# A change to a kernel

A Trainium2 kernel in raw Bass. Each change is traced through the code before it is run; then its result is given, and at the end why.

## The inputs

From the reference program:

~~~python
kernel_name = 'mk_early_fusion_embed_d1_tok_img768_r4_3b362c'
~~~

The reference program's inputs, by name, type and shape:

~~~text
x: float32 [8, 3, 128, 128]
x_txt: int32 [8, 128]
itok_BS_0_4999: int32 [8, 128]
mask_BS_i0_1: int32 [8, 128]
pos_BS: int32 [8, 128]
L0_tok_patch_w: float32 [192, 3, 16, 16]
L0_tok_patch_b: float32 [192]
L0_tok_ln_g: float32 [192]
L0_tok_ln_b: float32 [192]
L0_tok_qkv_w: float32 [192, 576]
L0_tok_qkv_b: float32 [576]
L0_tok_proj_w: float32 [192, 192]
L0_tok_proj_b: float32 [192]
L0_tok_ff1_w: float32 [192, 768]
L0_tok_ff1_b: float32 [768]
L0_tok_ff2_w: float32 [768, 192]
L0_tok_ff2_b: float32 [192]
L0_txt_word_table: float32 [30522, 192]
L0_txt_domain_table: float32 [1250, 128]
L0_txt_pos_table: float32 [128, 192]
L0_txt_type_table: float32 [2, 192]
L0_txt_proj_w: float32 [192, 128]
L0_txt_proj_b: float32 [192]
L0_txt_ln_gamma: float32 [192]
L0_txt_ln_beta: float32 [192]
L0_attn_ln1_g: float32 [192]
L0_attn_ln1_b: float32 [192]
L0_attn_attn_qkv_w: float32 [192, 576]
L0_attn_attn_qkv_b: float32 [576]
L0_attn_attn_proj_w: float32 [192, 192]
L0_attn_attn_proj_b: float32 [192]
L0_attn_ssm_qkv_w: float32 [192, 576]
L0_attn_ssm_qkv_b: float32 [576]
L0_attn_ssm_out_w: float32 [192, 192]
L0_attn_ssm_out_b: float32 [192]
L0_attn_ssm_ln_g: float32 [192]
L0_attn_ssm_ln_b: float32 [192]
L0_attn_out_w: float32 [192, 192]
L0_attn_out_b: float32 [192]
L0_attn_mlp_w1: float32 [192, 768]
L0_attn_mlp_b1: float32 [768]
L0_attn_mlp_w2: float32 [768, 192]
L0_attn_mlp_b2: float32 [192]
L0_attn_lnm_g: float32 [192]
L0_attn_lnm_b: float32 [192]
L0_ffn_gate_w: float32 [16, 192]
L0_ffn_shared_wg: float32 [2, 192, 768]
L0_ffn_shared_wu: float32 [2, 192, 768]
L0_ffn_shared_wd: float32 [2, 768, 192]
L0_ffn_wg: float32 [16, 192, 768]
L0_ffn_wu: float32 [16, 192, 768]
L0_ffn_wd: float32 [16, 768, 192]
~~~

## The kernel

This version passes the check below. Parts that the changes do not touch are left out, as marked.

~~~python
import numpy as np
import concourse.bass as bass
from concourse import mybir
from contextlib import ExitStack
F32 = mybir.dt.float32
I32 = mybir.dt.int32
U32 = mybir.dt.uint32
ALU = mybir.AluOpType
ACT = mybir.ActivationFunctionType
AX = mybir.AxisListType
B = 8
IMG = 64
TXT = 128
L = IMG + TXT
D = 192
DM = 128
DR = D - DM
REST = (slice(DR, DM), slice(0, DR))
FF = 768
FM = FF // 128
NH, DH = 12, 16
HG = NH // 4
NI = B * IMG
IT = NI // 128
PAIRS = B // 2
PT = 2 * L
TP = PT // 128
NT = PAIRS * TP
NTOK = B * L
E_R, E_S = 16, 2
NE = E_R + E_S
TOPK = 2
RT = (TOPK * NTOK + E_R * 127) // 128
NEG = -10000.0
WINDOW = 64
CH = L // 3
SQ = 5 * CH
HS = 32
UNITS = 6
GROUPS = PAIRS * HG
# ... lines 41 to 46 stand in the diff
DOWN_BANKS = (7, 5, 6)
CHUNKS = ((0, 0), (1, 0), (0, 1), (1, 1), (0, 2), (1, 2))
EARLY = 4
COLS = {}
_c = 0
for _name, _n in [("tok_ln_g", 2), ("tok_ln_b", 2), ("tok_ff1_b", FM), ("tok_ff2_b", 2), ("tok_q_b", HG),
                  ("tok_k_b", HG), ("tok_v_b", 2), ("tok_proj_b", 2), ("ln1_g", 2), ("ln1_b", 2), ("q_b", 3), ("k_b", 3),
                  ("attn_proj_b", 2), ("ssm_ln_g", 2), ("ssm_ln_b", 2),
                  ("lnm_g", 2), ("lnm_b", 2), ("mlp_b1", FM), ("iota", 1), ("kind", 1)]:
    COLS[_name] = _c
    _c += _n
NCOL = _c
ROWS = {}
_c = 0
for _name, _n in [("patch_b", D), ("out_b", D)]:
    ROWS[_name] = _c
    _c += _n
NROW = _c
def build(nc, a, out):
    ctx = ExitStack()
    with ctx:
        def sb(name, shape, dt=F32):
            return ctx.enter_context(nc.sbuf_tensor(name, shape, dt))
        def sem(name):
            return ctx.enter_context(nc.semaphore(name))
        ident = sb("ident", [128, 128])
        ones = sb("ones", [1, 512])
        cols = sb("cols", [128, NCOL])
        rows = sb("rows", [1, NROW])
        keep = sb("keep", [128, SQ], I32)
        causal = sb("causal", [128, L])
        rank = sb("rank", [128, NT, E_R])
        w_qk = sb("w_qk", [128, 3, 3, 128])
        w_v = sb("w_v", [128, 3, 2 * D])
        w_so = sb("w_so", [128, 3, D])
        w_out = sb("w_out", [128, 3, D])
        w_pt = sb("w_pt", [128, 2, D])
        w_po = sb("w_po", [128, 3, D])
        w_m1 = sb("w_m1", [128, 3, 3, 128])
        b_v = sb("b_v", [128, 2 * D])
        b_so = sb("b_so", [128, D])
        b_m2 = sb("b_m2", [128, D])
        parity = sb("parity", [128, 4])
        q_be = sb("q_be", [128, 3])
        phi_b = sb("phi_b", [128, 6])
        const_b = sb("const_b", [128, 2])
        const_all = sb("const_all", [128, 2, 128])
        const = sb("const", [128, D])
        eps_sum = sb("eps_sum", [128, 24])
        w_m2 = sb("w_m2", [128, FM, D])
        w_gate = sb("w_gate", [128, 2, E_R])
        minus_half = sb("minus_half", [128, 4])
        zeros = sb("zeros", [128, D])
        carrier = sb("carrier", [128, 1])
        carrier_p = sb("carrier_p", [128, 1])
        carrier_a = sb("carrier_a", [128, 16])
        h_sb = sb("h_sb", [128, IT + B, D])
        acc = sb("acc", [128, NT, D])
        X = sb("X", [128, 2, NTOK])
        chosen = sb("chosen", [128, TOPK, NT, E_R])
        weight = sb("weight", [128, TOPK, NT])
        earlier = sb("earlier", [128, 128])
        ones_sq = sb("ones_sq", [128, 128])
        steps = sb("steps", [128, NT])
        tile_no = sb("tile_no", [1, RT])
        st = sb("st", [128, TP, 6])
        st_in = sb("st_in", [128, IT + B, 6])
        mv_in = sb("mv_in", [128, IT + B, 2])
        ve_in = sb("ve_in", [128, IT + B])
        rs_in = sb("rs_in", [128, IT + B])
        mv = sb("mv", [128, 4, 2])
        ve = sb("ve", [128, 4])
        rs = sb("rs", [128, 4])
        PS = ctx.enter_context(nc.psum_tensor("PS", [128, 8, 512], F32))
        ld_const = sem("ld_const")
        ld_patch = sem("ld_patch")
        ld_tok = sem("ld_tok")
        ld_txt = sem("ld_txt")
        ld_attn = sem("ld_attn")
        ld_moe = sem("ld_moe")
# ... lines 127 to 131 left out
        names = """patch_mm a_ve a_rs a_z a_zT a_x a_ff1 a_h a_ff2 a_y a_mm a_q a_k a_vmm a_v a_pb a_s a_sub a_exp
# ... lines 133 to 143 left out
        S = {n: sem(n) for n in names}
# ... lines 145 to 148 left out
        w_tff2 = tb("w_tff2", [128, FM, D])
# ... lines 150 to 160 left out
        place_hot = tb("place_hot", [128, B, TXT])
# ... lines 162 to 197 left out
        va = tb2("va", [128, 2 * 2 * VB * NH, HS])
# ... lines 199 to 220 left out
        before = tb3("before", [128, NT, E_R])
# ... lines 222 to 289 left out
        def _(sp):
# ... lines 291 to 300 left out
            for dst, name in ((pe_tab, "pe_tab"), (w_tff2, "w_tff2"), (w_tv, "w_tv"), (w_tproj, "w_tproj")):
# ... lines 302 to 346 left out
        def _(pool):
# ... lines 348 to 352 left out
            pool.memset(ones_sq[:, :], 1.0)
# ... lines 354 to 490 left out
        def _(act):
# ... lines 492 to 517 left out
            for i in range(IT):
                act.wait_ge(S["a_sub"], i + 1)
                act.activation(pA[:, i % 2, :, :], pA[:, i % 2, :, :], ACT.Exp).then_inc(S["a_exp"], 1)
# ... lines 521 to 729 left out
        def _(dve):
# ... lines 731 to 762 left out
            dve.tensor_scalar(place_hot[:, :, :].rearrange("p b t -> p (b t)"), place[:, :], col("iota"), None, ALU.is_equal
# ... lines 764 to 1168 left out
        def _(pe):
# ... lines 1170 to 1177 left out
            for _ in range(WARM):
                pe.matmul(PS[:, 7, 0:D], ones_sq[:, :], zeros[:, :], start=True, stop=True)
# ... lines 1180 to 1190 left out
                pe.wait_ge(S["a_z"], i + 1)
                at = slice(128 * i, 128 * i + 128)
                turn_split(PS[:, 4, at], PS[:, 5, at], zA[:, i, :]).then_inc(S["a_zT"], 1)
            def text_terms(k):
                if k < 2:
                    pe.wait_ge(S["t_dc"], k + 1)
                    pe.wait_ge(S["t_hot"], 2)
                    pe.wait_ge(ld_txt, 7 * 16)
                else:
                    pe.wait_ge(S["t_rd"], 2 * k - 2)
                for b in (2 * k, 2 * k + 1):
                    mm = accumulate(PS[:, 6 + k % 2, D * (b % 2):D * (b % 2) + D],
                                    [(domT[:, b, :], w_txt[:, :]), (place_hot[:, b, :], w_pos[:, :]), (kind_hot[:, b, :], w_kind[:, :])])
                mm.then_inc(S["t_pm"], 1)
            def in_pairs(w, k, x, a, b, done):
                pe.matmul(PS[:, a, :], w[:, k, 0, :], x[:, 0, :], start=True, stop=False, skip_group_check=True)
                pe.matmul(PS[:, b, :], w[:, k, 1, :], x[:, 1, :], start=True, stop=False, skip_group_check=True)
                pe.matmul(PS[:, a, :], w[DR:128, k, 2, :], x[DR:128, 1, :], start=False, stop=True, skip_group_check=True
                          ).then_inc(S[done], 1)
                pe.matmul(PS[:, b, :], w[0:DR, k, 2, :], x[0:DR, 0, :], start=False, stop=True, skip_group_check=True
                          ).then_inc(S[done], 1)
            def tok_up(src, base, bank0):
                for k in range(3):
                    if k == 2:
                        pe.wait_ge(S["a_h"], base + 2)
                    in_pairs(w_tff1, k, src, bank0 + 2 * k % 4, bank0 + 2 * k % 4 + 1, "a_ff1")
            pe.wait_ge(ld_tok, 7 * 16)
            pe.wait_ge(S["a_x"], 2)
            tok_up(xT, 0, 0)
            text_terms(0)
            text_terms(1)
            for m in range(FM):
                pe.wait_ge(S["a_h"], m + 1)
                for c in range(2):
                    mm = pe.matmul(PS[:, 4 + c, :], w_tff2[:, m, DR * c:DR * c + 128], h1T[:, m, :], start=(m == 0), stop=(m == FM - 1),
                                   skip_group_check=True)
                    if m == FM - 1:
                        mm.then_inc(S["a_ff2"], 1)
            text_terms(2)
            text_terms(3)
            pe.wait_ge(S["a_y"], 2)
            for g in range(HG):
                if g == 2:
                    pe.wait_ge(S["a_q"], 1)
                    pe.wait_ge(S["a_k"], 1)
                in_pairs(w_tqk, g, y1T, (2 * g) % 4, (2 * g) % 4 + 1, "a_mm")
            for c in range(2):
                pe.matmul(PS[:, 4 + c, HP * 128 - 512:HP * 128 - 511], w_tproj[:, c, :], col("tok_v_b", c), start=True, stop=False,
                          skip_group_check=True)
            for c, rows_c in enumerate(REST):
                pe.matmul(PS[:, 4 + c, HP * 128 - 512:HP * 128 - 511], w_tproj[rows_c, 2, :],
                          cols[rows_c, COLS["tok_v_b"] + 1 - c:COLS["tok_v_b"] + 2 - c],
                          start=False, stop=True, skip_group_check=True).then_inc(S["a_pb"], 1)
            pe.wait_ge(S["t_rd"], B)
            for k in range(2):
                for w in range(4 * k, 4 * k + 4):
                    for half in range(2):
                        mm = accumulate(PS[64 * half:64 * half + 64, 6 + k, 96 * (w % 4):96 * (w % 4) + 96],
                                        [(y1T[:, 0, IMG * w:IMG * w + IMG], w_tv[:, 0, 96 * half:96 * half + 96]),
                                         (y1T[DR:128, 1, IMG * w:IMG * w + IMG], w_tv[DR:128, 1, 96 * half:96 * half + 96])])
                mm.then_inc(S["a_vmm"], 1)
            def img_scores(i):
                if i >= 1:
                    pe.wait_ge(S["a_sub"], i)
                for w in range(2):
                    at = 128 * i + IMG * w
                    for r in range(4):
                        for g in range(HG):
                            mm = pe.matmul(PS[IMG * w:IMG * w + IMG, r, IMG * g:IMG * g + IMG],
                                           tq[32 * r:32 * r + DH, g, at:at + IMG], tk[32 * r:32 * r + DH, g, at:at + IMG],
                                           start=True, stop=True)
                mm.then_inc(S["a_s"], 1)
            def img_turn_outputs(i):
                pe.wait_ge(S["a_on"], i + 1)
                turn_split(PS[:, 7, 256:384], PS[:, 7, 384:512], oA[:, i, :]).then_inc(S["a_oT"], 1)
            pe.wait_ge(S["a_q"], HG)
            pe.wait_ge(S["a_k"], HG)
            img_scores(0)
            pe.wait_ge(S["a_v"], 2)
            pe.wait_ge(S["a_pb"], 3)
# ... lines 1271 to 1279 stand in the diff
                mm.then_inc(S["a_pT"], 1)
                if i >= 1:
                    img_turn_outputs(i - 1)
                    pe.wait_ge(S["a_at"], i)
                pe.wait_ge(S["a_ptc"], i + 1)
                for k in range(HP):
                    for w in range(2):
                        for half in range(2):
                            keys = slice(64 * half, 64 * half + 64)
                            mm = pe.matmul(PS[IMG * w:IMG * w + IMG, 6 + half, (DH + 1) * k:(DH + 1) * (k + 1)],
                                           ptA[keys, k, IMG * w:IMG * w + IMG], tv[keys, 2 * i + w, k, :], start=True, stop=True)
                mm.then_inc(S["a_o"], 1)
            img_turn_outputs(IT - 1)
            pe.wait_ge(S["a_at"], IT)
            for c in range(2):
                pe.matmul(PS[:, 2 + c, :], w_tproj[:, c, :], aTA[:, c, :], start=True, stop=False, skip_group_check=True)
            for c, rows_c in enumerate(REST):
                pe.matmul(PS[:, 2 + c, :], w_tproj[rows_c, 2, :], aTA[rows_c, 1 - c, :], start=False, stop=True, skip_group_check=True
                          ).then_inc(S["a_pj"], 1)
            def turn_text(n):
                pe.wait_ge(S["p_z"], 4 * n + 4)
                if n >= 1:
                    pe.wait_ge(S["p_xn"], n)
                for b in range(4 * n, 4 * n + 4):
                    at = slice(128 * (b % 4), 128 * (b % 4) + 128)
                    mm = turn_split(PS[:, 0, at], PS[:, 1, at], words[:, b, :])
                mm.then_inc(S["p_zT"], 1)
            turn_text(0)
            pe.wait_ge(S["a_x1"], 2)
            tok_up(y1T, FM, 2)
            turn_text(1)
            for i in range(IT):
                if i >= 2:
                    pe.wait_ge(S["h_img"], i - 1)
                at = slice(128 * i, 128 * i + 128)
                for m in range(FM):
                    if i == 0:
                        pe.wait_ge(S["a_h"], FM + m + 1)
                    pe.matmul(PS[:, 6 + i % 2, 0:D], h1T[:, m, at], w_tff2[:, m, :], start=(m == 0), stop=False, skip_group_check=True)
                pe.matmul(PS[:, 6 + i % 2, 0:128], y1T[:, 0, at], ident[:, :], start=False, stop=False, skip_group_check=True)
                pe.matmul(PS[:, 6 + i % 2, 128:D], y1T[DR:128, 1, at], ident[DR:128, DR:128], start=False, stop=True, skip_group_check=True
                          ).then_inc(S["a_hmm"], 1)
            pe.wait_ge(S["p_xn"], 2)
            for i in range(IT):
                if i >= 2:
                    pe.wait_ge(S["p_xn"], 2 + i - 1)
                pe.wait_ge(S["p_z"], B + i + 1)
                turn_split(PS[:, 2 * (i % 2), 0:128], PS[:, 2 * (i % 2) + 1, 0:128], zA[:, i, :]).then_inc(S["p_zT"], 1)
            def project(p, k, banks):
                at = slice(PT * p, PT * p + PT)
                a, b = banks
                pe.matmul(PS[:, a, 0:PT], w_qk[:, k, 0, :], X[:, 0, at], start=True, stop=False, skip_group_check=True)
                pe.matmul(PS[:, b, 0:PT], w_qk[:, k, 1, :], X[:, 1, at], start=True, stop=False, skip_group_check=True)
                pe.matmul(PS[:, a, 0:PT], w_qk[DR:128, k, 2, :], X[DR:128, 1, at], start=False, stop=True, skip_group_check=True
                          ).then_inc(S["pj_mm"], 1)
                pe.matmul(PS[:, b, 0:PT], w_qk[0:DR, k, 2, :], X[0:DR, 0, at], start=False, stop=True, skip_group_check=True
                          ).then_inc(S["pj_mm"], 1)
            def project_values(p, s, banks):
                a, b = banks
                first = PT * p + L * s
                head, tail = slice(first, first + 128), slice(first + CH, first + L)
                pe.matmul(PS[:, a, 0:2 * D], X[:, 0, head], w_v[:, 0, :], start=True, stop=False, skip_group_check=True)
                pe.matmul(PS[:, b, 0:2 * D], X[:, 1, tail], w_v[:, 1, :], start=True, stop=False, skip_group_check=True)
                pe.matmul(PS[:, a, 0:2 * D], X[DR:128, 1, head], w_v[DR:128, 2, :], start=False, stop=True, skip_group_check=True
                          ).then_inc(S["v_mm"], 1)
                pe.matmul(PS[:, b, 0:2 * D], X[0:DR, 0, tail], w_v[0:DR, 2, :], start=False, stop=True, skip_group_check=True
                          ).then_inc(S["v_mm"], 1)
            def sum_values(p):
                pe.wait_ge(S["v_out"], 4 * p + 4)
                pe.wait_ge(S["vi_copy"], 2 * p + 2)
                for s in range(2):
                    at = slice(D * s, D * s + D)
                    pe.matmul(PS[0:1, 7, at], ones_sq[CH:128, 0:1], values_at(p, s, VT, CH, 128), start=True, stop=True)
                    pe.matmul(PS[0:1, 6, at], ones_sq[0:CH, 0:1], values_at(p, s, VI, 0, CH), start=True, stop=True)
                for s in range(2):
                    mm = pe.matmul(PS[CH:CH + 1, 7, D * s:D * s + D], ones_sq[:, 0:1], values_at(p, s, VT), start=True, stop=True)
                mm.then_inc(S["su_mm"], 1)
            def scores(q, j):
                g, odd = divmod(j, 2)
                first = PT * q
# ... lines 1360 to 1698 left out
            for k, w in enumerate((earlier, ones_sq)):
# ... lines 1700 to 1747 left out
def layout(i):
# ... lines 1749 to 1777 left out
    a["w_tff2"] = chunks(i["L0_tok_ff2_w"], 128)
# ... lines 1779 to 1855 left out
~~~

## The check

Each version is built for the chip and then run in the instruction-level simulator with its race detector on. The run must end, and the outputs must be finite and agree with the reference within bounds. A version can fail by a data race, a semaphore race, a deadlock, NaN or inf, wrong values, a read of memory that it has not written, or a refusal by the build. The simulator fills memory that was never written with NaN and refuses most reads of bytes that still belong to an earlier tile.

## Change 1, to the kernel above

~~~diff
--- before.py
+++ after.py
@@ -41,6 +41,7 @@
 HP = NH // 2
 TURNED_HEADS = [4 * (k % HG) + k // HG for k in list(range(0, NH, 2)) + list(range(1, NH, 2))]
 WARM = 18
+SPARE = 6
 VA, V2A, VT, V2T, VI = range(5)
 VB = 5
 UP_BANKS = (5, 6, 7, 5, 6, 7)
@@ -1271,9 +1272,11 @@
             for i in range(IT):
                 if i + 1 < IT:
                     img_scores(i + 1)
-                pe.wait_ge(S["a_exp"], i + 1)
                 if i >= 1:
                     pe.wait_ge(S["a_ptc"], i)
+                for _ in range(SPARE):
+                    pe.matmul(PS[:, 5, 256:256 + D], ones_sq[:, :], w_tff2[:, 0, :], start=True, stop=True)
+                pe.wait_ge(S["a_exp"], i + 1)
                 for k in range(HP):
                     mm = pe.transpose(PS[:, 4 + k // 4, 128 * (k % 4):128 * (k % 4) + 128],
                                       pA[:, i % 2, 2 * k:2 * k + 2, :].rearrange("p h k -> p (h k)"), ident[:, :])
~~~

### Trace

1. The hunks.
 - Hunk 1 adds the constant `SPARE = 6`.
 - Hunk 2, in the `for i in range(IT)` loop on PE, moves `pe.wait_ge(S["a_exp"], i + 1)` below the `a_ptc` wait. Between the two it adds six matmuls reading `ones_sq` and `w_tff2[:, 0, :]` and writing PSUM bank 5, columns 256 to 447. No semaphore is incremented by them.

2. `SPARE` is a new module name. The name printed nearby is `WARM`, and the inner loop variable is `_`, which leaves `i` alone. IT = 8·64/128 = 4, so the loop adds 24 matmuls.

3. Are the operands legal? Stationary `ones_sq[:, :]` is [128, 128] F32 and moving `w_tff2[:, 0, :]` is [128, 192] F32 (D = 192). The output `PS[:, 5, 256:448]` is [128, 192] F32, ending before column 512, so it stays in one 2 KiB bank. The shapes agree: K = 128 on both, M = 128, N = 192. TensorE reads SBUF and writes PSUM, as it must.

4. Are both operands written before the first read? `pool.memset(ones_sq[:, :], 1.0)` fills one; PE already reads all of it in the `WARM` loop, though the wait ahead of that loop is left out. `w_tff2` is loaded by the printed loop on `sp`. PE passes `pe.wait_ge(ld_tok, 7 * 16)` and then reads `w_tff2[:, m, DR * c:DR * c + 128]` for every m and both c; at m = 0 these cover columns 0 to 191. So the very bytes have already been used as weights by PE. Could a later stage have overwritten them? The second pass, `pe.matmul(PS[:, 6 + i % 2, 0:D], h1T[:, m, at], w_tff2[:, m, :], ...)`, comes after this loop on the same queue, so the weights must still be live here and any reuse must wait past that read.

5. Who holds bank 5 at i = 0? Its earlier contents are the turned z, the first ff2 result and the bias columns.
 - The ff2 result: `pe.wait_ge(S["a_y"], 2)` stands before the bias matmuls, which already write bank 5.
 - The bias: HP = 6, so it sits at column 768 − 512 = 256 of banks 4 and 5, exactly the first column the spare matmuls overwrite. Can the value be lost before it is read? The two REST matmuls raise `a_pb` to 2. The loop is entered after `pe.wait_ge(S["a_pb"], 3)`, and the third increment cannot come from those matmuls. It must come from another instruction, naturally the one that takes the bias; its line is left out. This wait stands ahead of the loop and is not moved.

6. Did the `a_exp` wait protect bank 5 as well? Exp works in SBUF `pA`, while the scores it follows occupy banks 0 to 3 (r = 0..3). Spares at i = 0 may run during subtraction or Exp, but these touch other banks. The value outputs use banks 6 and 7, with `pe.wait_ge(S["a_v"], 2)` also ahead. The transposes read `pA`, and `a_exp` i + 1 still stands before them.

7. What of i = 1, 2, 3? Transposes use bank 4 for k = 0..3 and bank 5 columns 0 to 255 for k = 4, 5. The columns are disjoint from the spares, but a collision is by bank × quadrant, as the Trainium skill's page PSUM — Partial Sum Buffer states. The copy to `ptA` reads bank 5. At i = 1 the spares follow `wait_ge(S["a_ptc"], 1)`; at i = 3, `a_ptc` 3. The preceding trip already waited for the same value before reading `ptA`. The next copy waits for transposes raising `a_pT`, which follow the spares on PE. The skill's page on TensorE says matmuls start and complete in program order, so the copy finds the spares finished.

8. Does `start=True` wreck an open group? It clears the bits of bank 5 in all four quadrants. The bias group was closed, and transposes follow as complete writes; no accumulation spans the spares. Unordered writes from different row tiles of one tiling mode into one bank × quadrant would collide, but neighbours of the spares in bank 5 are full 128-row operations, and the 64-row bias matmuls finished before `a_pb` reached 3. `img_scores` uses small row tiles in banks 0 to 3 only.

9. Can the reordered waits deadlock? `a_ptc` i depends on trip i − 1's transposes, already issued. `a_exp` i + 1 depends on `img_scores(i)`, issued a trip earlier. Neither producer needs the spares. Semaphore counts are unchanged.

10. Is the spare result ever read? Printed later PE uses of PSUM begin with `start=True`, and the next bank 5 writes are the transposes. No printed reader takes columns 256 to 447.

11. Weighing: no fault closes as found. The riskiest access is the write to bank 5 column 256 at i = 0, closed by `pe.wait_ge(S["a_pb"], 3)`, with the reader's line unseen as the remaining doubt; `a_ptc` closes the later trips. The forecast is a pass with only added PE time.

Verdict before the run: it passes the check (chance of passing: 93 in 100).

### Result

The version passed the check.

## Why change 1 passed

A near version failed with a data race:

~~~text
RaceCondition: Single-core race (core 0)
READ(place_hot) without proper synchronization with prior op WRITE(va) which is Pool instruction #56, but this READ is only synchronized with Pool instructions through #51.
Prior Instruction I-355 :  PL Memset wait:S[t_pm]>=4 out=[dt.float32@va_set+16:[[7680, 128], [32, 240]]] mode=Const constant=1065353216 
Current Instruction I-3327 :  PE Matmult out=[dt.float32@PS_set+2816:[[4096, 128], [1, 256]]] in=[dt.float32@place_hot_set:[[1024, 128], [1, 256]], dt.float32@ones_sq_set:[[128, 128], [1, 128]]] start_tensor_calc=True stop_tensor_calc=True tile_size=(128, 128) tile_position=(0, 0) 
~~~

From that version to this one:

~~~diff
--- before.py
+++ after.py
@@ -1276,5 +1276,5 @@
                     pe.wait_ge(S["a_ptc"], i)
                 for _ in range(SPARE):
-                    pe.matmul(PS[:, 5, 256:512], ones_sq[:, :], place_hot[:, 0:2, :].rearrange("p b t -> p (b t)"), start=True, stop=True)
+                    pe.matmul(PS[:, 5, 256:256 + D], ones_sq[:, :], w_tff2[:, 0, :], start=True, stop=True)
                 pe.wait_ge(S["a_exp"], i + 1)
                 for k in range(HP):
~~~

The easiest break is the lifetime of the borrowed operand. `w_tff2` is loaded by the loop on `sp`, and PE reads it in the first ff2 pass, after `pe.wait_ge(ld_tok, 7 * 16)`, `tok_up(xT, 0, 0)` and two `text_terms` calls. The second pass, `pe.matmul(PS[:, 6 + i % 2, 0:D], h1T[:, m, at], w_tff2[:, m, :], ...)`, reads it again after this loop, so its bytes must still hold the weights when the spares run.

The near version differs only in the moving operand and the output width. It read `place_hot`, whose last printed PE use is `text_terms(3)`, the fourth increment of `t_pm`. The message shows Pool's memset of `va` waiting for `S[t_pm]>=4` and writing ones, one element in every 32, into bytes that `place_hot` had held, while PE is synchronized with Pool only through #51, not #56. The spares came after that release, so nothing ordered their read with the memset.

The deciding rule comes from the message: a read must be synchronized with the write that takes over its bytes. In the output, column 256 of bank 5 held the bias; `pe.wait_ge(S["a_pb"], 3)` precedes the loop. The third increment's line is left out, so the bias read is likely what raises it. For later trips `pe.wait_ge(S["a_ptc"], i)` precedes the spares.

On a chip. No chip run of this version is shown, and a pass in the simulator leaves that open.

The trace in hindsight. The forecast was right. Step 4 decided it, through the later read of `w_tff2`.

Step 9 says "`img_scores(i)`, issued a trip earlier": for i = 0 it is issued before the loop, by `img_scores(0)`; the conclusion stands. Step 10 says "Printed later PE uses of PSUM begin with `start=True`": the printed `pe.transpose` and `turn_split` calls show no such flag; the disjoint columns, 0 to 255 against 256 to 447, still hold.

Step 5 rests on a left-out line for the third `a_pb` increment, and step 10 on unseen readers. The pass settles both for the simulator.

To carry over. When filler matmuls borrow an existing SBUF tensor, check that its bytes are still live at that point, for instance through a later read on the same queue, rather than already released to another tensor by a semaphore counting its last real use.
